# A change to a kernel

A Trainium2 kernel in raw Bass. Each change is traced through the code before it is run; then its result is given, and at the end why.

## The inputs

The reference program's inputs, by name, type and shape:

~~~text
L0_attn_x: float32 [8, 512, 128]
L0_attn_Wq: float32 [128, 128]
L0_attn_bq: float32 [128]
L0_attn_Wk: float32 [128, 128]
L0_attn_bk: float32 [128]
L0_attn_Wv: float32 [128, 128]
L0_attn_bv: float32 [128]
L0_attn_Wo: float32 [128, 128]
L0_attn_bo: float32 [128]
L0_ffn_g1: float32 [128]
L0_ffn_be1: float32 [128]
L0_ffn_mix_w: float32 [128, 128]
L0_ffn_mix_b: float32 [128]
L0_ffn_g2: float32 [128]
L0_ffn_be2: float32 [128]
L0_ffn_router_w: float32 [128, 8]
L0_ffn_w1: float32 [8, 128, 512]
L0_ffn_b1: float32 [8, 512]
L0_ffn_w2: float32 [8, 512, 128]
L0_ffn_b2: float32 [8, 128]
L0_c: float32 [8, 128]
L0_wmod: float32 [128, 768]
L1_attn_phase: float32 [4, 128]
L1_attn_Wq: float32 [128, 512]
L1_attn_bq: float32 [512]
L1_attn_Wk: float32 [128, 512]
L1_attn_bk: float32 [512]
L1_attn_Wv: float32 [128, 512]
L1_attn_bv: float32 [512]
L1_attn_Wo: float32 [512, 128]
L1_attn_bo: float32 [128]
L1_ffn_Wqkv: float32 [6, 128, 3072]
L1_ffn_q_scale: float32 [6, 64]
L1_ffn_k_scale: float32 [6, 64]
L1_ffn_Wo: float32 [6, 1024, 128]
L1_ffn_ln_g: float32 [6, 128]
L1_ffn_ln_b: float32 [6, 128]
L1_ffn_W1: float32 [6, 128, 682]
L1_ffn_b1: float32 [6, 682]
L1_ffn_W2: float32 [6, 341, 128]
L1_ffn_b2: float32 [6, 128]
L1_c: float32 [8, 128]
L1_wmod: float32 [128, 768]
~~~

## The kernel

This version passes the check below. Parts that the changes do not touch are left out, as marked.

~~~python
from contextlib import ExitStack
import numpy as np
import concourse.bass as bass
from concourse import mybir
F32 = mybir.dt.float32
BF16 = mybir.dt.bfloat16
ACT = mybir.ActivationFunctionType
ALU = mybir.AluOpType
AX_X = mybir.AxisListType.X
B, T, D = 8, 512, 128
P = 128
TT = T // P
EPS = 1e-5
BANK = 512
NEG = -1e30
H0, HD0 = 16, 8
# ... lines 17 to 19 left out
INNER = H2 * HD2
QK_SCALE = 8.0
DI = 341
PADW = WIN + 1
# ... lines 24 to 31 left out
    half = HD0 // 2
# ... lines 33 to 42 left out
    pick = np.zeros((P, H0, P), f)
# ... lines 44 to 62 left out
    scale = (base[None, :] ** power[:, None]).astype(f)
    scale = np.concatenate([scale, scale], 1)
# ... lines 65 to 77 left out
        self.nc, self.ctx = nc, ctx
    def sb(self, ctx, name, shape, dt=F32):
        return ctx.enter_context(self.nc.sbuf_tensor(name, shape, dt))
    def ps(self, ctx, name, shape, dt=F32):
# ... lines 82 to 84 left out
def prelude(core, A, C):
# ... lines 86 to 92 left out
    S = core
    with ExitStack() as ctx:
# ... lines 95 to 108 left out
        with nc.Block() as block:
            @block.sync
            def _(sp):
                for g in range(4):
                    sp.dma_start(xt[:, 8 * g:8 * g + 8, :],
                                 A["L0_attn_x"].rearrange("b t d -> (b t) d")[1024 * g:1024 * g + 1024, :]
                                 .rearrange("(n p) d -> p n d", p=P)).then_inc(loaded, 16)
                for n, ap in (("L0_attn_bk", S.bq[:, 1:2]), ("L0_attn_bq", S.bq[:, 0:1]), ("L0_attn_bo", S.bo0[:, :])):
                    sp.dma_start(ap, column(A[n])).then_inc(small, 16)
                sp.dma_start(S.bv0[:, :], across(A["L0_attn_bv"])).then_inc(small, 16)
                sp.wait_ge(loaded, 64)
                sp.wait_ge(small, 16 * NSMALL)
            @block.gpsimd
            def _(pool):
                pool.dma_start(S.pick[:, :, :].rearrange("p h m -> p (h m)"), C["pick"]).then_inc(cast, 16)
                pool.dma_start(S.identb[:, :], C["ident"]).then_inc(cast, 16)
                pool.memset(S.xa[:, :, 0:PADW], 0.0)
                pool.memset(S.xb[:, :, 0:PADW], 0.0)
                pool.wait_ge(cast, 32)
            @block.tensor
            def _(pe):
# ... lines 130 to 142 left out
                for l in range(2):
                    for j in range(6):
                        at = (l * 6 + j) * B
                        mm = pe.matmul(pm[:, 1, at:at + B], wmod[:, l, P * j:P * j + P], sct[:, l, :],
# ... lines 147 to 198 left out
def norm_stage(core, source, target, scale, shift, batches=B):
    nc, S = core.nc, core
# ... lines 201 to 204 left out
    def stage(before):
        with ExitStack() as ctx:
# ... lines 207 to 209 left out
            with nc.Block() as block:
# ... lines 211 to 225 left out
                def _(act):
                    act.preload_act_table_set("natural_log_exp_and_others")
                    for r in range(batches // U):
# ... lines 229 to 234 left out
                        for u in range(U):
# ... lines 236 to 239 left out
                            act.activation(work[:, u, :], work[:, u, :], ACT.Exp, scale=-0.5).then_inc(rstd_ready, 1)
                @block.vector
                def _(dve):
                    for b in range(batches):
                        u = b % U
                        dve.wait_ge(rstd_ready, before + b + 1)
                        dve.tensor_tensor(work[:, u, :], pc[:, u, :], work[:, u, :], ALU.mult).then_inc(scaled, 1)
                        dve.wait_ge(scaled, before + b + 1)
                        dve.tensor_scalar(target(b), work[:, u, :], scale(b), shift(b), ALU.mult, ALU.add).then_inc(done, 1)
# ... lines 249 to 266 stand in the diff
        mb = core.sb(ctx, "a0_maxparts", [96, T], BF16)
        pt = core.sb(ctx, "a0_probs", [P, 4, T])
        os_ = core.sb(ctx, "a0_o", [P, 2, T])
        rc = core.sb(ctx, "a0_rsum", [P, TT, GH])
        on = core.sb(ctx, "a0_onorm", [P, TT, P])
        of = core.sb(ctx, "a0_of", [P, T])
        tx = core.sb(ctx, "a0_tx", [P, T])
        ring = core.ps(ctx, "a0_ring", [P, 4, BANK])
        og = core.ps(ctx, "a0_og", [P, 2, BANK])
# ... lines 276 to 405 stand in the diff
                    dve.wait_ge(sm["part_step"], k + 1)
                    dve.tensor_tensor(rem[:, 0, :], t2[0:H0, :], mb[0:H0, :], ALU.subtract).then_inc(sm["part_step"], 1)
                    dve.wait_ge(sm["part_step"], k + 2)
                    dve.tensor_copy(mid[:, :], rem[:, 0, :]).then_inc(sm["part_step"], 1)
                    dve.wait_ge(sm["part_step"], k + 3)
                    dve.tensor_copy(mb[32:32 + H0, :], mid[:, :]).then_inc(sm["part_step"], 1)
# ... lines 412 to 417 stand in the diff
                        dve.reciprocal(rc[:, :, :], t[:, :, :, HD0]).then_inc(sm["onorm_step"], 1)
                        dve.wait_ge(sm["onorm_step"], b * 8 + 2 * g + 2)
                        o = on[:, :, GH * HD0 * g:GH * HD0 * (g + 1)].rearrange("p c (j d) -> p c j d", j=GH)
                        dve.tensor_tensor(o, t[:, :, :, 0:HD0], rc[:, :, :].unsqueeze(3).broadcast_to([P, TT, GH, HD0]),
                                          ALU.mult).then_inc(sm["onorm_step"], 1)
                    dve.wait_ge(sm["y_done"], b + 1)
                    dve.tensor_scalar(tx[:, :], t2[:, :], S.bo0[:, 0:1], S.mod[:, 0, 2, bass.ds(b, 1)], ALU.add,
# ... lines 425 to 430 stand in the diff
    with ExitStack() as ctx:
        w = core.sb(ctx, "mix_w", [P, P])
        bias = core.sb(ctx, "mix_b", [P, 1])
        tmp = core.sb(ctx, "mix_tmp", [P, 4, T])
        pm = core.ps(ctx, "mix_ps", [P, 4, BANK])
        with nc.Block() as block:
            @block.sync
            def _(sp):
                sp.dma_start(w[:, :], A["L0_ffn_mix_w"]).then_inc(loaded, 16)
                sp.dma_start(bias[:, :], column(A["L0_ffn_mix_b"])).then_inc(loaded, 16)
            @block.tensor
            def _(pe):
                pe.wait_ge(loaded, 32)
                for b in range(B):
                    if b >= 4:
                        pe.wait_ge(step, b - 3)
                    pe.matmul(pm[:, b % 4, :], w[:, :], S.xa[:, b, PADW:], start=True, stop=True).then_inc(mixed, 1)
            @block.vector
            def _(dve):
                dve.wait_ge(loaded, 32)
                for b in range(B):
                    dve.wait_ge(mixed, b + 1)
                    dve.scalar_tensor_tensor(out=tmp[:, b % 4, :], in0=pm[:, b % 4, :], scalar=bias[:, 0:1],
                                             in1=S.xa[:, b, PADW:], op0=ALU.add, op1=ALU.add).then_inc(step, 1)
                    dve.wait_ge(step, b + 1)
                    dve.tensor_tensor(S.h[:, b, :], S.h[:, b, :], tmp[:, b % 4, :], ALU.add).then_inc(done, 1)
def router_stage(core, A, comb, b1t, b2t):
    nc, S = core.nc, core
    loaded = core.sem("rt_loaded")
    logits, biases, step = core.sem("rt_logits"), core.sem("rt_biases"), core.sem("rt_step")
    exp_done, turned, taken = core.sem("rt_exp"), core.sem("rt_turned"), core.sem("rt_taken")
    zeroed = core.sem("rt_zeroed")
    N = B * TT
    with ExitStack() as ctx:
# ... lines 465 to 469 left out
        mx, sm = core.sb(ctx, "rt_max", [P, N]), core.sb(ctx, "rt_sum", [P, N])
# ... lines 471 to 473 left out
        parts = core.sb(ctx, "rt_parts", [P, N, 96])
        pl = core.ps(ctx, "rt_pl", [P, BANK])
        pb = core.ps(ctx, "rt_pb", [P, BANK])
        pt = core.ps(ctx, "rt_pt", [P, 4, BANK])
        with nc.Block() as block:
            @block.sync
            def _(sp):
                sp.dma_start(w[:, :], A["L0_ffn_router_w"]).then_inc(loaded, 16)
                sp.dma_start(b1[:, :], A["L0_ffn_b1"].rearrange("e (c p) -> (e c) p", p=P)).then_inc(loaded, 16)
                sp.dma_start(b2[:, :], A["L0_ffn_b2"]).then_inc(loaded, 16)
                sp.dma_start(low[:, :], A["lower"]).then_inc(loaded, 16)
            @block.tensor
            def _(pe):
                pe.wait_ge(loaded, 64)
                for n in range(N):
                    b, c = n // TT, n % TT
                    mm = pe.matmul(pl[:, E0 * n:E0 * n + E0], S.xa[:, b, PADW + P * c:PADW + P * c + P], w[:, :],
# ... lines 491 to 502 left out
            def _(act):
                act.preload_act_table_set("natural_log_exp_and_others")
                act.wait_ge(step, 2)
                act.activation(pr[:, :, :], pr[:, :, :], ACT.Exp).then_inc(exp_done, 1)
                for b in range(B):
                    act.wait_ge(turned, b + 1)
                    act.activation(comb[:, b, :], pt[0:96, b % 4, :], ACT.Identity).then_inc(taken, 1)
            @block.gpsimd
            def _(pool):
                pool.memset(parts[:, :, :], 0.0).then_inc(zeroed, 1)
# ... lines 513 to 556 left out
def experts_stage(core, comb, w1, w2, b1t, b2t):
    nc, S = core.nc, core
    FC = F0 // P
    NH = E0 * FC
    sm = {n: core.sem("ex_" + n) for n in "h_done h_ready y_done c_done c_ready y_ready acc_ready x_ready".split()}
    with ExitStack() as ctx:
        hs = core.sb(ctx, "ex_hs", [P, 2 * FC, T])
# ... lines 564 to 567 left out
        py = core.ps(ctx, "ex_py", [P, 2, BANK])
        pc = core.ps(ctx, "ex_pc", [P, 2, BANK])
        with nc.Block() as block:
            @block.tensor
            def _(pe):
                pe.wait_ge(S.experts_loaded, 32)
                with pe.Fori(0, B) as b:
# ... lines 575 to 583 left out
                    def down(e):
                        pe.wait_ge(sm["y_ready"], b * E0 + e + 1)
                        for f in range(FC):
                            n = e * FC + f
                            pe.wait_ge(sm["h_ready"], b * NH + n + 5)
                            mm = pe.matmul(py[:, e % 2, :], w2[:, e, f, :], hs[:, n % (2 * FC), :], start=(f == 0),
# ... lines 590 to 597 left out
            def _(act):
# ... lines 599 to 601 left out
                with act.Fori(0, B) as b:
                    for e in range(E0):
# ... lines 604 to 611 left out
                        act.activation(cs[:, e % 2, :], pc[:, e % 2, :], ACT.Identity).then_inc(sm["c_ready"], 1)
            @block.vector
            def _(dve):
                dve.sem_inc(sm["y_ready"], 2)
                dve.sem_inc(sm["y_done"], 2)
                dve.sem_inc(sm["x_ready"], 1)
                with dve.Fori(0, B) as b:
                    for e in range(E0):
                        dve.wait_ge(sm["y_done"], b * E0 + e + 3)
                        dve.wait_ge(sm["c_ready"], b * E0 + e + 3)
                        dve.wait_ge(sm["acc_ready"], b * E0 + e + 1)
                        dve.scalar_tensor_tensor(out=ys[:, e % 2, :], in0=py[:, e % 2, :], scalar=b2t[:, e:e + 1],
                                                 in1=cs[:, e % 2, :], op0=ALU.add, op1=ALU.mult).then_inc(sm["y_ready"], 1)
                    dve.wait_ge(sm["acc_ready"], b * E0 + E0 + 2)
                    dve.scalar_tensor_tensor(out=S.xr[:, b, :], in0=acc[:, :], scalar=S.mod[:, 0, 5, bass.ds(b, 1)],
                                             in1=S.xr[:, b, :], op0=ALU.mult, op1=ALU.add).then_inc(sm["x_ready"], 1)
            @block.gpsimd
            def _(pool):
                pool.sem_inc(sm["acc_ready"], 2)
                with pool.Fori(0, B) as b:
                    pool.wait_ge(sm["x_ready"], b + 1)
                    for e in range(E0):
                        pool.wait_ge(sm["y_ready"], b * E0 + e + 3)
                        if e:
# ... lines 636 to 642 stand in the diff
        w2 = core.sb(ctx, "moe_w2", [P, E0, F0 // P, P])
        comb = core.sb(ctx, "moe_comb", [96, B, T], BF16)
        b1t, b2t = core.sb(ctx, "moe_b1", [P, 32]), core.sb(ctx, "moe_b2", [P, 8])
        gb = core.sb(ctx, "moe_norms", [P, 4])
        S.experts_loaded, gains = core.sem("experts_loaded"), core.sem("gains_loaded")
        with nc.Block() as block:
            @block.sync
            def _(sp):
                for i, n in enumerate(("g1", "be1", "g2", "be2")):
                    sp.dma_start(gb[:, i:i + 1], column(A["L0_ffn_" + n])).then_inc(gains, 16)
                sp.dma_start(w1[:, :, :], A["L0_ffn_w1"].rearrange("e d f -> d e f")).then_inc(S.experts_loaded, 16)
                sp.dma_start(w2[:, :, :, :], A["L0_ffn_w2"].rearrange("e (c p) d -> p e c d", p=P)).then_inc(S.experts_loaded, 16)
# ... lines 655 to 660 stand in the diff
        router_stage(core, {**A, "lower": C["lower"]}, comb, b1t, b2t)
        experts_stage(core, comb, w1, w2, b1t, b2t)
def attention1(core, A, C):
    nc, S = core.nc, core
    sm = {n: core.sem("a1_" + n) for n in ("loaded loaded_cast trig_step trig_ready sin_done hs_ready proj_done act_ready dve_ready s_done v_done "
                                           "max_ready sub_ready exp_done sum_ready rsum_ready norm_ready t_done t_ready "
                                           "v_ready o_done o_ready y_done gated x_ready start setup").split()}
    NB = T // TB
    NG = NB // 4
    SCALE = float(HD1) ** -0.5
    TWO_PI = 2 * np.pi
    TP_HI = float(np.float32(6.28125))
    TP_LO = float(TWO_PI - 6.28125)
    MAGIC = 1.5 * 2.0 ** 23
    with ExitStack() as ctx:
# ... lines 676 to 687 left out
        hs = core.sb(ctx, "a1_hs", [P, T])
# ... lines 689 to 693 left out
        at = core.sb(ctx, "a1_pt", [P, 2, 4, P])
        mx, su, rs = (core.sb(ctx, "a1_" + n, [P, 2, 4]) for n in ("max", "sum", "rsum"))
        ot = core.sb(ctx, "a1_o", [P, H1, T])
        tx = core.sb(ctx, "a1_tx", [P, T])
        ring = core.ps(ctx, "a1_ring", [P, 4, BANK])
        ps = core.ps(ctx, "a1_s", [P, 2, BANK])
        po = core.ps(ctx, "a1_po", [P, BANK])
        py = core.ps(ctx, "a1_py", [P, BANK])
        with nc.Block() as block:
# ... lines 703 to 722 left out
                    pool.tensor_copy(hs[:, :], S.h[:, b, :]).then_inc(sm["hs_ready"], 1)
# ... lines 724 to 730 left out
            def _(pe):
                pe.wait_ge(sm["loaded"], NLOAD)
                pe.wait_ge(sm["setup"], 1)
                pe.sem_inc(sm["v_done"], 1)
                pe.sem_inc(sm["t_done"], 2)
                with pe.Fori(0, B) as b:
# ... lines 737 to 748 left out
                    def scores(g):
# ... lines 750 to 755 left out
                        for i in range(4):
                            for part in range(2):
                                mm = pe.matmul(ps[:, g % 2, P * i:P * i + P],
# ... lines 759 to 764 left out
                        for h in range(H1):
                            for i in range(4):
                                at_ = TB * (4 * g + i)
                                mm = pe.matmul(ring[TB * h:TB * h + TB, g % 2, P * i:P * i + P], hs[:, at_:at_ + TB],
# ... lines 769 to 777 left out
                    def weighted(g):
# ... lines 779 to 781 left out
                        for i in range(4):
                            mm = pe.matmul(po[:, P * i:P * i + P], vs[:, g % 2, i, :], at[:, g % 2, i, :], start=True, stop=True)
# ... lines 784 to 793 left out
                    for j in range(H1):
                        mm = pe.matmul(py[:, :], wo[:, j, :], ot[:, :, :].rearrange("p h (r j) -> p h r j", j=H1)[:, :, :, j],
# ... lines 796 to 825 left out
                dve.sem_inc(sm["v_ready"], 1)
                dve.sem_inc(sm["sub_ready"], 2)
                dve.sem_inc(sm["o_ready"], 1)
                dve.sem_inc(sm["x_ready"], 1)
# ... lines 830 to 832 left out
                dve.sem_inc(sm["y_done"], 1)
# ... lines 834 to 870 left out
                            dve.tensor_reduce(mx[:, i, :], S4, AX_X, ALU.max).then_inc(sm["max_ready"], 1)
# ... lines 872 to 895 left out
                    dve.tensor_tensor(S.xr[:, b, :], S.xr[:, b, :], tx[:, :], ALU.add).then_inc(sm["x_ready"], 1)
NPAIR = H2 // 2
NT = B * TT
NW = P // WIN
class LocalAttention:
# ... lines 901 to 904 left out
        self.core = core
        self.sm = {n: core.sem("la_" + n) for n in self.NAMES}
        self.xs_ready = [core.sem("la_xs%d_ready" % i) for i in range(TT)]
        sb = lambda name, shape, dt=F32: core.sb(ctx, "la_" + name, shape, dt)
# ... lines 909 to 917 left out
        self.sq, self.t1, self.t2 = (self.work[:, i, :, :] for i in range(3))
# ... lines 919 to 925 left out
        self.mx, self.su, self.rs = (sb(n, [P, 2, NPAIR]) for n in ("max", "sum", "rsum"))
# ... lines 927 to 930 left out
        nc, S, sm = self.core.nc, self.core, self.sm
# ... lines 932 to 934 left out
            def _(sp):
                for i, n in enumerate(("cos2", "sin2")):
                    sp.dma_start(self.rope[:, i, :, :, :].rearrange("p t k d -> p (t k d)"), C[n]).then_inc(loaded, 16)
                sp.wait_ge(loaded, 32)
            @block.gpsimd
            def _(pool):
                pool.dma_start(self.maskf[:, :, :].rearrange("p n m -> p (n m)"), C["mask2"]).then_inc(cast, 16)
                pool.memset(self.qb[:, :, :, :].rearrange("p a b c -> p (a b c)"), 0.0)
                pool.memset(self.pb[:, :, :, :, :, :].rearrange("p a b c d e -> p (a b c d e)"), 0.0)
                pool.memset(self.kt[:, 0, :, 0:WIN], 0.0)
                pool.wait_ge(cast, 16)
            @block.vector
            def _(dve):
                dve.wait_ge(cast, 16)
                dve.tensor_copy(self.mask[:, :, :, :], self.maskf[:, :, :].unsqueeze(2).broadcast_to([P, 2, NPAIR, 2 * WIN])).then_inc(ready, 1)
                for n in ("qkn_ready", "cos_ready", "o_taken", "add_ready"):
                    dve.sem_inc(sm[n], 2)
                for n in ("proj_done", "s_done", "pt_done", "o_done", "y_done", "pt_taken", "x_ready", "sin_ready", "ssmax_ready",
                          "rn_ready", "pn_ready", "v_taken", "turn_done"):
                    dve.sem_inc(sm[n], 4)
    def layer(self, layer, weights_count, src, dst, A):
        nc, S, sm = self.core.nc, self.core, self.sm
# ... lines 957 to 967 left out
        with ExitStack() as ctx:
            pa = S.ps(ctx, "la_pa", [P, 4, BANK])
            ring = S.ps(ctx, "la_ring", [P, 4, BANK])
            with nc.Block() as block:
                @block.tensor
                def _(pe):
                    def project(n, b, i, k):
                        if k == 0:
                            pe.wait_ge(me.xs_ready[i], 32 * (layer * B + b) + 32)
                            pe.wait_ge(sm["x_ready"], G(n) + 1)
                        pe.wait_ge(sm["sin_ready"], 2 * G(n - 1) + k + 1 + 4)
                        for half in range(2):
                            at = INNER * k + BANK * half
                            mm = pe.matmul(pa[:, 2 * k + half, :], me.xs[:, i, WIN:], me.wqkv[:, at:at + BANK], start=True, stop=True)
                        mm.then_inc(sm["proj_done"], 1)
# ... lines 983 to 1204 left out
                def _(dve):
# ... lines 1206 to 1224 left out
                    def rope(n, i, k):
# ... lines 1226 to 1232 left out
                        t2 = me.t2[:, k, :].rearrange("p (h d) -> p h d", h=H2)
# ... lines 1234 to 1248 left out
                        dve.tensor_reduce(me.mx[:, u, :], sc, AX_X, ALU.max).then_inc(sm["max_ready"], 1)
# ... lines 1250 to 1259 left out
                    def add_x(n, b, i):
                        dve.wait_ge(sm["y_done"], G(n) + 1 + 4)
                        at = slice(PADW + P * i, PADW + P * i + P)
                        dve.tensor_tensor(dst[:, b, at], pa[:, 0, 0:P], src[:, b, at], ALU.add).then_inc(sm["x_ready"], 1)
# ... lines 1264 to 1291 left out
def ffn_layer(core, F, layer, src, dst):
    nc, S, sm = core.nc, core, F.sm
    NC = 3
    sizes = [P, P, DI - 2 * P]
    with ExitStack() as ctx:
        pa = core.ps(ctx, "ff_pa", [P, NC, BANK])
        pg = core.ps(ctx, "ff_pg", [P, NC, BANK])
        py = core.ps(ctx, "ff_py", [P, 2, BANK])
        with nc.Block() as block:
# ... lines 1301 to 1307 left out
            def _(pe):
                def one(b, u):
# ... lines 1310 to 1317 left out
                    for c in range(NC):
                        pe.wait_ge(sm["h_ready"], NC * G(b) + c + 4)
                        mm = pe.matmul(py[:, u, :], F.w2[0:sizes[c], c, :], F.hs[0:sizes[c], u, c, :], start=(c == 0),
# ... lines 1321 to 1324 left out
            def _(act):
                def one(b, u):
                    for c in range(NC):
                        act.wait_ge(sm["gate_done"], NC * G(b) + c + 1)
                        act.wait_ge(sm["h_ready"], NC * G(b) + c + 1)
                        act.activation(F.gl[0:sizes[c], c, :], pg[0:sizes[c], c, :], ACT.Gelu,
                                       bias=F.b1[0:sizes[c], 3 + c:4 + c]).then_inc(sm["gelu_ready"], 1)
                act.preload_act_table_set("gelu_and_others")
                loop(act, one)
            @block.vector
            def _(dve):
                def one(b, u):
                    dve.wait_ge(sm["y_done"], G(b) + 1)
                    for c in range(NC):
                        dve.wait_ge(sm["a_done"], NC * G(b) + c + 1)
                        dve.wait_ge(sm["gelu_ready"], NC * G(b) + c + 4)
                        dve.scalar_tensor_tensor(out=F.hs[0:sizes[c], u, c, :], in0=pa[0:sizes[c], c, :],
                                                 scalar=F.b1[0:sizes[c], c:c + 1], in1=F.gl[0:sizes[c], c, :],
                                                 op0=ALU.add, op1=ALU.mult).then_inc(sm["h_ready"], 1)
                    dve.wait_ge(sm["y_done"], G(b) + 3)
                    dve.scalar_tensor_tensor(out=dst[:, b, PADW:], in0=py[:, u, :], scalar=F.b2[:, 0:1],
                                             in1=src[:, b, PADW:], op0=ALU.add, op1=ALU.add).then_inc(sm["x_ready"], 1)
                loop(dve, one)
class FeedForward:
    def __init__(self, core, ctx, work):
        self.sm = {n: core.sem("ff_" + n) for n in "gate_done a_done gelu_ready h_ready y_done x_ready shifted".split()}
        sb = lambda name, shape: core.sb(ctx, "ff_" + name, shape)
# ... lines 1352 to 1354 left out
        self.hs = flat[:, 0:6 * T].rearrange("p (u c t) -> p u c t", u=2, c=3)
        self.gl = flat[:, 6 * T:9 * T].rearrange("p (c t) -> p c t", c=3)
def shift_stage(core, F, layer, src):
    nc, S = core.nc, core
    with nc.Block() as block:
        @block.vector
        def _(dve):
            for b in range(B):
                dve.tensor_copy(S.h[0:64, b, :], src[0:64, b, PADW:])
        @block.scalar
# ... lines 1365 to 1371 stand in the diff
    with ExitStack() as ctx:
        L = LocalAttention(core, ctx)
        F = FeedForward(core, ctx, L.work)
        def load_attention(sp, l):
# ... lines 1376 to 1388 left out
        norm_stage(S, lambda b: S.xr[:, b, :], lambda b: S.xa[:, b, PADW:],
                   lambda b: S.mod[:, 1, 4, b:b + 1], lambda b: S.mod[:, 1, 3, b:b + 1])(5 * B)
        L.setup(A, C)
        norm = norm_stage(core, lambda b: S.h[:, b, :], lambda b: S.h[:, b, :], lambda b: F.lnp[:, 0:1], lambda b: F.lnp[:, 1:2])
        with nc.Block() as block:
            @block.sync
            def _(sp):
                load_attention(sp, 0)
            @block.vector
            def _(dve):
                for n, k in (("gelu_ready", 3), ("h_ready", 3), ("x_ready", 2), ("y_done", 2)):
                    dve.sem_inc(F.sm[n], k)
        with nc.Fori(0, DEPTH) as layer:
            with nc.Block() as block:
                @block.sync
                def _(sp):
                    with nc.allow_non_contiguous_dma("small vectors turned onto the partitions"):
                        load_feedforward(sp, layer)
# ... lines 1407 to 1409 left out
                def _(sp):
                    sp.wait_ge(S.weights_f, 160 * layer + 160)
                    load_attention(sp, (layer + 1) % DEPTH)
# ... lines 1413 to 1415 left out
        with nc.Block() as block:
            @block.sync
            def _(sp):
                sp.wait_ge(S.weights_a, 64 * DEPTH + 64)
            @block.vector
            def _(dve):
# ... lines 1422 to 1428 stand in the diff
        S.xr = S.sb(ctx, "xr", [P, B, T])
        S.h = S.sb(ctx, "h", [P, B, T])
        S.xa = S.sb(ctx, "xa", [P, B, XW])
        S.xb = S.sb(ctx, "xb", [P, B, XW])
        S.ident, S.mean, S.center = (S.sb(ctx, n, [P, P]) for n in ("ident", "mean", "center"))
        S.identb = S.sb(ctx, "identb", [P, P], BF16)
        S.mod = S.sb(ctx, "mod", [P, 2, 6, B])
        S.eps = S.sb(ctx, "eps", [P, 1])
        S.half_range = S.sb(ctx, "half_range", [P, 1])
        l0 = ctx.enter_context(ExitStack())
        S.cos0, S.sin0 = (S.sb(l0, n, [P, T]) for n in ("cos0", "sin0"))
        S.swap0, S.headmask0 = S.sb(l0, "swap0", [P, P]), S.sb(l0, "headmask0", [P, H0])
        S.pick = S.sb(l0, "pick", [P, H0, P], BF16)
        S.bq = S.sb(l0, "bq", [P, 4])
        S.bo0 = S.sb(l0, "bo0", [P, 1])
        S.bv0 = S.sb(l0, "bv0", [P, P])
        S.w0 = S.sb(l0, "w0", [P, 6, P])
        S.norms = 0
        S.norm_sems = [S.sem("norm_" + n) for n in ("centered", "squared", "var", "ln", "rstd", "scaled", "done")]
        S.constants_set = S.sem("constants_set")
        with nc.Block() as block:
            @block.vector
            def _(dve):
                dve.memset(S.eps[:, :], EPS).then_inc(S.constants_set, 1)
# ... lines 1453 to 1468 stand in the diff
    with ExitStack() as ctx:
        px = core.ps(ctx, "out_px", [P, 4, BANK])
        xt = core.sb(ctx, "out_tokens", [P, B, T])
        with nc.Block() as block:
            @block.tensor
            def _(pe):
                for n in range(B):
                    if n >= 4:
                        pe.wait_ge(taken, n - 3)
                    for c in range(TT):
                        tr = pe.transpose(px[:, n % 4, P * c:P * c + P], src[:, n, P * c:P * c + P], S.ident[:, :])
                    tr.then_inc(turned, 1)
            @block.scalar
            def _(act):
                for n in range(B):
                    act.wait_ge(turned, n + 1)
                    act.activation(xt[:, n, :], px[:, n % 4, :], ACT.Identity).then_inc(taken, 1)
            @block.sync
            def _(sp):
                for n in range(B):
                    sp.wait_ge(taken, n + 1)
                    sp.dma_start(out[n].rearrange("(c p) d -> p c d", p=P),
                                 xt[:, n, :].rearrange("p (c d) -> p c d", c=TT)).then_inc(stored, 16)
                sp.wait_ge(stored, 16 * B)
# ... lines 1493 to 1515 left out
~~~

## The check

Each version is built for the chip and then run in the instruction-level simulator with its race detector on. The run must end, and the outputs must be finite and agree with the reference within bounds. A version can fail by a data race, a semaphore race, a deadlock, NaN or inf, wrong values, a read of memory that it has not written, or a refusal by the build. The simulator fills memory that was never written with NaN and refuses most reads of bytes that still belong to an earlier tile.

## Change 1, to the kernel above

~~~diff
--- before.py
+++ after.py
@@ -249,18 +249,26 @@
     return stage
 def attention0(core):
     nc, S = core.nc, core
-    names = ("proj_done rope_step q_ready v_done v_ready kmask_ready score_done max_ready maxt_done part_step gated "
-             "st_done exp_done pv_done o_ready ot_done onorm_step of_done of_ready y_done x_ready hs_ready "
-             "start").split()
+    names = ("proj_done rope_step q_ready parts_step v_done v_ready rep_done rep_taken score_done max_ready maxt_done "
+             "part_step rows_ready gated st_done exp_done pv_done o_ready ot_done onorm_step of_done of_ready y_done "
+             "x_ready hs_ready zeroed sel_ready").split()
     sm = {n: core.sem("a0_" + n) for n in names}
     NS = H0 * TT
+    NE = NS // 2
     GH = 4
+    NP = 3
+    KR = NP * NP * HD0
+    MR = 96
+    KM = MR + NP
     with ExitStack() as ctx:
         hs = core.sb(ctx, "a0_hs", [P, T])
         ta, tb = core.sb(ctx, "a0_ta", [P, 2, T]), core.sb(ctx, "a0_tb", [P, 2, T])
         qk = core.sb(ctx, "a0_qk", [P, 2, T])
+        rest = core.sb(ctx, "a0_rest", [P, 2, T])
+        parts = core.sb(ctx, "a0_parts", [P, NP, 2, T], BF16)
+        sel = core.sb(ctx, "a0_sel", [P, 2, NP, H0, KR], BF16)
+        qs = core.sb(ctx, "a0_stacked", [P, 2, H0, T], BF16)
         vv = core.sb(ctx, "a0_v", [P, TT, H0, 32])
-        km = core.sb(ctx, "a0_km", [P, H0, T])
         mx = core.sb(ctx, "a0_max", [P, TT, H0])
         rem = core.sb(ctx, "a0_rem", [H0, 2, T])
         mid = core.sb(ctx, "a0_mid", [H0, T], BF16)
@@ -276,130 +284,181 @@
         t1 = core.ps(ctx, "a0_t1", [P, BANK])
         t2 = core.ps(ctx, "a0_t2", [P, BANK])
         with nc.Block() as block:
-            def copy_out(act, b, g):
-                act.wait_ge(sm["pv_done"], b * NS + 16 * g + 16)
-                if g >= 2:
-                    act.wait_ge(sm["ot_done"], b * 4 + g - 1)
-                act.activation(os_[:, g % 2, :], og[:, g % 2, :], ACT.Identity).then_inc(sm["o_ready"], 1)
-            def maxima(dve, b, h):
-                for c in range(TT):
-                    n = h * TT + c
-                    dve.wait_ge(sm["score_done"], b * NS + n + 1)
-                    dve.tensor_reduce(mx[:, c, h:h + 1], ring[:, n % 4, :], AX_X, ALU.max, negate=True).then_inc(sm["max_ready"], 1)
+            def sequences(eng, one):
+                with eng.Fori(0, B - 1) as b:
+                    one(b, False)
+                one(B - 1, True)
+            def head_of(n):
+                return n // (GH * TT), n // GH % TT, n % GH
             @block.gpsimd
             def _(pool):
-                pool.memset(vv[:, :, :, :].rearrange("p c h m -> p (c h m)"), 0.0).then_inc(sm["start"], 1)
-                pool.wait_ge(sm["start"], 1)
-                pool.memset(vv[:, :, :, HD0:HD0 + 1], 1.0).then_inc(sm["start"], 1)
-                pool.memset(mb[:, :], 0.0).then_inc(sm["start"], 1)
-                with pool.Fori(0, B) as b:
+                pool.memset(vv[:, :, :, :].rearrange("p c h m -> p (c h m)"), 0.0).then_inc(sm["zeroed"], 1)
+                pool.wait_ge(sm["zeroed"], 1)
+                pool.memset(vv[:, :, :, HD0:HD0 + 1], 1.0).then_inc(sm["zeroed"], 1)
+                pool.wait_ge(sm["zeroed"], 2)
+                pool.memset(qs[64:P, :, :, :].rearrange("p x h t -> p (x h t)"), 0.0).then_inc(sm["zeroed"], 1)
+                pool.wait_ge(sm["zeroed"], 3)
+                pool.memset(qs[MR:KM, 1, :, :].rearrange("p h t -> p (h t)"), 1.0).then_inc(sm["zeroed"], 1)
+                pool.wait_ge(sm["zeroed"], 4)
+                pool.tensor_copy(hs[:, :], S.h[:, 0, :]).then_inc(sm["hs_ready"], 1)
+                with pool.Fori(0, B - 1) as b:
                     pool.wait_ge(sm["v_done"], b + 1)
-                    pool.tensor_copy(hs[:, :], S.h[:, b, :]).then_inc(sm["hs_ready"], 1)
+                    pool.tensor_copy(hs[:, :], S.h[:, b + 1, :]).then_inc(sm["hs_ready"], 1)
+            @block.sync
+            def _(sp):
+                def rows(b, last):
+                    sp.wait_ge(sm["part_step"], b * 6 + 6)
+                    for i in range(NP):
+                        sp.dma_start(qs[MR + i:MR + i + 1, 0, :, :],
+                                     mb[32 * i:32 * i + H0, :]).then_inc(sm["rows_ready"], 16)
+                sequences(sp, rows)
             @block.tensor
             def _(pe):
-                pe.sem_inc(sm["v_done"], 1)
-                with pe.Fori(0, B) as b:
-                    pe.wait_ge(sm["hs_ready"], b + 1)
-                    pe.wait_ge(sm["exp_done"], b * NS + 1)
-                    for i, w in enumerate((0, 4, 1, 5)):
-                        pe.matmul(ring[:, i, :], S.w0[:, w, :], hs[:, :], start=True, stop=True).then_inc(sm["proj_done"], 1)
+                def project(b, i):
+                    if i == 0:
+                        pe.wait_ge(sm["hs_ready"], b + 1)
+                    else:
+                        pe.wait_ge(sm["rope_step"], b * 4 + i)
+                    pe.matmul(t2[:, :], S.w0[:, (0, 4, 1, 5)[i], :], hs[:, :], start=True, stop=True).then_inc(sm["proj_done"], 1)
+                def one(b, last):
                     pe.wait_ge(sm["onorm_step"], b * 8 + 1)
                     for c in range(TT):
                         mm = pe.matmul(t1[:, P * c:P * c + P], hs[:, P * c:P * c + P], S.w0[:, 2, :], start=True, stop=True)
                     mm.then_inc(sm["v_done"], 1)
-                    for n in range(NS):
-                        h, c = n // TT, n % TT
-                        if c == 0:
-                            pe.wait_ge(sm["kmask_ready"], b * H0 + h + 1)
-                        if n >= 4:
-                            pe.wait_ge(sm["max_ready"], b * NS + n - 3)
-                        pe.matmul(ring[:, n % 4, :], qk[:, 0, P * c:P * c + P], km[:, h, :], start=True,
-                                  stop=True).then_inc(sm["score_done"], 1)
-                    pe.wait_ge(sm["max_ready"], b * NS + NS)
+                    def stack(h):
+                        if h == 0:
+                            pe.wait_ge(sm["parts_step"], b * 4 + 4)
+                            pe.wait_ge(sm["o_ready"], b * 4 + 1)
+                        else:
+                            pe.wait_ge(sm["rep_taken"], b * H0 + h)
+                        for x in range(2):
+                            for i in range(NP):
+                                mm = pe.matmul(og[0:KR, x, :], sel[:, x, i, h, :], parts[:, i, x, :], start=(i == 0),
+                                               stop=(i == NP - 1))
+                        mm.then_inc(sm["rep_done"], 1)
+                    def largest(h):
+                        pe.wait_ge(sm["rep_taken"], b * H0 + h + 1)
+                        for c in range(TT):
+                            n = h * TT + c
+                            if n >= 4 and n % 2 == 0:
+                                pe.wait_ge(sm["max_ready"], b * NE + (n - 4) // 2 + 1)
+                            pe.matmul(ring[:, n % 4, :], qs[0:KR, 0, h, P * c:P * c + P], qs[0:KR, 1, h, :], start=True,
+                                      stop=True).then_inc(sm["score_done"], 1)
+                    pe.wait_ge(sm["exp_done"], b * NE + 1)
+                    for h in range(H0 + 1):
+                        if h < H0:
+                            stack(h)
+                        if h:
+                            largest(h - 1)
+                    pe.wait_ge(sm["max_ready"], b * NE + NE)
                     pe.wait_ge(sm["x_ready"], b + 1)
                     for c in range(TT):
                         tr = pe.transpose(t2[0:H0, P * c:P * c + P], mx[:, c, :], S.ident[:, :])
                     tr.then_inc(sm["maxt_done"], 1)
-                    pe.wait_ge(sm["part_step"], b * 6 + 6)
+                    pe.wait_ge(sm["rows_ready"], b * 16 * NP + 16 * NP)
                     def scores(n):
-                        h, c = n // TT, n % TT
-                        if n >= 4:
-                            pe.wait_ge(sm["exp_done"], b * NS + n - 2)
-                        pe.matmul(ring[:, n % 4, :], km[:, h, P * c:P * c + P], qk[:, 0, :], start=True, stop=False)
-                        pe.matmul(ring[:, n % 4, :], S.pick[0:96, h, :], mb[:, :], start=False,
-                                  stop=True).then_inc(sm["st_done"], 1)
+                        g, c, j = head_of(n)
+                        if n >= 4 and n % 2 == 0:
+                            pe.wait_ge(sm["exp_done"], b * NE + (n - 4) // 2 + 2)
+                        pe.matmul(ring[:, n % 4, :], qs[0:KM, 1, GH * g + j, P * c:P * c + P], qs[0:KM, 0, GH * g + j, :],
+                                  start=True, stop=True).then_inc(sm["st_done"], 1)
                     def weighted(n):
-                        h, c = n // TT, n % TT
-                        g, j = h // GH, h % GH
-                        pe.wait_ge(sm["exp_done"], b * NS + n + 2)
+                        g, c, j = head_of(n)
+                        pe.wait_ge(sm["exp_done"], b * NE + n // 2 + 2)
+                        if n == 0:
+                            pe.wait_ge(sm["v_ready"], b + 1)
                         if g >= 2 and n % (GH * TT) == 0:
-                            pe.wait_ge(sm["o_ready"], b * 4 + g - 1)
-                        pe.matmul(og[32 * j:32 * j + 32, g % 2, :], vv[:, c, h, :], pt[:, n % 4, :], start=(c == 0),
+                            pe.wait_ge(sm["o_ready"], b * 4 + g)
+                        pe.matmul(og[32 * j:32 * j + 32, g % 2, :], vv[:, c, GH * g + j, :], pt[:, n % 4, :], start=(c == 0),
                                   stop=(c == TT - 1)).then_inc(sm["pv_done"], 1)
                     def turn_out(g):
-                        pe.wait_ge(sm["o_ready"], b * 4 + g + 1)
+                        pe.wait_ge(sm["o_ready"], b * 4 + g + 2)
                         if g:
                             pe.wait_ge(sm["onorm_step"], b * 8 + 2 * g + 1)
                         for c in range(TT):
                             tr = pe.transpose(t1[:, P * c:P * c + P], os_[:, g % 2, P * c:P * c + P], S.ident[:, :])
                         tr.then_inc(sm["ot_done"], 1)
-                    LAG = 2
+                    LAG = 4
                     for n in range(NS + LAG):
                         if n < NS:
                             scores(n)
                         if n >= LAG:
                             weighted(n - LAG)
-                        if n % (GH * TT) == 6 and n > GH * TT:
+                        if n % (GH * TT) == 8 and n > GH * TT:
                             turn_out(n // (GH * TT) - 1)
+                        if not last and n in (5, 9, 13, 17):
+                            project(b + 1, n // 4 - 1)
                     turn_out(3)
                     pe.wait_ge(sm["onorm_step"], b * 8 + 9)
+                    if not last:
+                        pe.wait_ge(sm["rope_step"], b * 4 + 8)
                     for c in range(TT):
                         tr = pe.transpose(t2[:, P * c:P * c + P], on[:, c, :], S.ident[:, :])
                     tr.then_inc(sm["of_done"], 1)
                     pe.wait_ge(sm["of_ready"], b + 1)
                     pe.matmul(t2[:, :], S.w0[:, 3, :], of[:, :], start=True, stop=True).then_inc(sm["y_done"], 1)
+                for i in range(4):
+                    project(0, i)
+                pe.wait_ge(sm["zeroed"], 4)
+                pe.wait_ge(sm["sel_ready"], 7)
+                sequences(pe, one)
             @block.scalar
             def _(act):
+                def one(b, last):
+                    def copy_out(g):
+                        act.wait_ge(sm["pv_done"], b * NS + GH * TT * (g + 1))
+                        if g >= 2:
+                            act.wait_ge(sm["ot_done"], b * 4 + g - 1)
+                        act.activation(os_[:, g % 2, :], og[:, g % 2, :], ACT.Identity).then_inc(sm["o_ready"], 1)
+                    for h in range(H0):
+                        act.wait_ge(sm["rep_done"], b * H0 + h + 1)
+                        act.activation(qs[0:KR, :, h, :], og[0:KR, :, :], ACT.Identity).then_inc(sm["rep_taken"], 1)
+                    for m in range(NE):
+                        act.wait_ge(sm["st_done"], b * NS + 2 * m + 2)
+                        if m >= 2:
+                            act.wait_ge(sm["pv_done"], b * NS + 2 * m - 2)
+                        s = 2 * m % 4
+                        act.activation(pt[:, s:s + 2, :], ring[:, s:s + 2, :], ACT.Exp,
+                                       scale=float(HD0) ** -0.5).then_inc(sm["exp_done"], 1)
+                        if m % 8 == 3 and m > 8:
+                            copy_out(m // 8 - 1)
+                    copy_out(3)
+                    act.wait_ge(sm["of_done"], b + 1)
+                    act.activation(of[:, :], t2[:, :], ACT.Identity).then_inc(sm["of_ready"], 1)
                 act.preload_act_table_set("natural_log_exp_and_others")
                 act.sem_inc(sm["exp_done"], 1)
-                with act.Fori(0, B) as b:
-                    for n in range(NS):
-                        act.wait_ge(sm["st_done"], b * NS + n + 1)
-                        if n >= 4:
-                            act.wait_ge(sm["pv_done"], b * NS + n - 3)
-                        act.activation(pt[:, n % 4, :], ring[:, n % 4, :], ACT.Exp,
-                                       scale=float(HD0) ** -0.5).then_inc(sm["exp_done"], 1)
-                        if n % 16 == 5 and n > 16:
-                            copy_out(act, b, n // 16 - 1)
-                    copy_out(act, b, 3)
-                    act.wait_ge(sm["of_done"], b + 1)
-                    act.activation(of[:, :], t2[:, :], ACT.Identity).then_inc(sm["of_ready"], 1)
+                act.sem_inc(sm["o_ready"], 1)
+                act.wait_ge(sm["zeroed"], 4)
+                sequences(act, one)
             @block.vector
             def _(dve):
-                dve.sem_inc(sm["onorm_step"], 1)
-                dve.sem_inc(sm["x_ready"], 1)
-                dve.wait_ge(sm["start"], 3)
-                with dve.Fori(0, B) as b:
+                def prepare(b):
                     for i in range(2):
-                        dve.wait_ge(sm["proj_done"], b * 4 + 2 * i + 1)
-                        dve.scalar_tensor_tensor(out=ta[:, i, :], in0=ring[:, 2 * i, :], scalar=S.bq[:, i:i + 1],
-                                                 in1=S.cos0[:, :], op0=ALU.add, op1=ALU.mult).then_inc(sm["rope_step"], 1)
-                        dve.wait_ge(sm["proj_done"], b * 4 + 2 * i + 2)
-                        dve.scalar_tensor_tensor(out=tb[:, i, :], in0=ring[:, 2 * i + 1, :], scalar=S.bq[:, 2 + i:3 + i],
-                                                 in1=S.sin0[:, :], op0=ALU.add, op1=ALU.mult).then_inc(sm["rope_step"], 1)
-                        dve.wait_ge(sm["rope_step"], b * 4 + 2 * i + 2)
-                        dve.tensor_tensor(qk[:, i, :], ta[:, i, :], tb[:, i, :], ALU.add).then_inc(sm["q_ready"], 1)
-                    dve.wait_ge(sm["v_done"], b + 2)
+                        for half, (table, out) in enumerate(((S.cos0, ta), (S.sin0, tb))):
+                            dve.wait_ge(sm["proj_done"], b * 4 + 2 * i + half + 1)
+                            at = 2 * half + i
+                            dve.scalar_tensor_tensor(out=out[:, i, :], in0=t2[:, :], scalar=S.bq[:, at:at + 1], in1=table[:, :],
+                                                     op0=ALU.add, op1=ALU.mult).then_inc(sm["rope_step"], 1)
+                    dve.wait_ge(sm["rope_step"], b * 4 + 4)
+                    dve.tensor_tensor(qk[:, :, :], ta[:, :, :], tb[:, :, :], ALU.add).then_inc(sm["q_ready"], 1)
+                    dve.wait_ge(sm["q_ready"], b + 1)
+                    dve.tensor_copy(parts[:, 0, :, :], qk[:, :, :]).then_inc(sm["parts_step"], 1)
+                    dve.wait_ge(sm["parts_step"], b * 4 + 1)
+                    dve.tensor_tensor(rest[:, :, :], qk[:, :, :], parts[:, 0, :, :], ALU.subtract).then_inc(sm["parts_step"], 1)
+                    dve.wait_ge(sm["parts_step"], b * 4 + 2)
+                    dve.tensor_copy(parts[:, 1, :, :], rest[:, :, :]).then_inc(sm["parts_step"], 1)
+                    dve.wait_ge(sm["parts_step"], b * 4 + 3)
+                    dve.tensor_tensor(parts[:, 2, :, :], rest[:, :, :], parts[:, 1, :, :], ALU.subtract).then_inc(sm["parts_step"], 1)
+                def one(b, last):
+                    dve.wait_ge(sm["v_done"], b + 1)
                     dve.tensor_tensor(vv[:, :, :, 0:HD0], t1[:, :].rearrange("p (c h d) -> p c h d", c=TT, h=H0),
                                       S.bv0[:, :].rearrange("p (h d) -> p h d", h=H0).unsqueeze(1).broadcast_to([P, TT, H0, HD0]),
                                       ALU.add).then_inc(sm["v_ready"], 1)
-                    dve.wait_ge(sm["q_ready"], b * 2 + 2)
-                    for h in range(H0):
-                        dve.tensor_scalar(km[:, h, :], qk[:, 1, :], S.headmask0[:, h:h + 1], None,
-                                          ALU.mult).then_inc(sm["kmask_ready"], 1)
-                        if h:
-                            maxima(dve, b, h - 1)
-                    maxima(dve, b, H0 - 1)
+                    for m in range(NE):
+                        h, c = m // 2, m % 2 * 2
+                        dve.wait_ge(sm["score_done"], b * NS + 2 * m + 2)
+                        dve.tensor_reduce(mx[:, c:c + 2, h], ring[:, 2 * m % 4:2 * m % 4 + 2, :], AX_X, ALU.max,
+                                          negate=True).then_inc(sm["max_ready"], 1)
                     dve.wait_ge(sm["maxt_done"], b + 1)
                     k = b * 6
                     dve.tensor_copy(mb[0:H0, :], t2[0:H0, :]).then_inc(sm["part_step"], 1)
@@ -412,6 +471,8 @@
                     dve.tensor_tensor(rem[:, 1, :], rem[:, 0, :], mid[:, :], ALU.subtract).then_inc(sm["part_step"], 1)
                     dve.wait_ge(sm["part_step"], k + 5)
                     dve.tensor_copy(mb[64:64 + H0, :], rem[:, 1, :]).then_inc(sm["part_step"], 1)
+                    if not last:
+                        prepare(b + 1)
                     for g in range(4):
                         dve.wait_ge(sm["ot_done"], b * 4 + g + 1)
                         t = t1[:, :].rearrange("p (c j m) -> p c j m", c=TT, j=GH)
@@ -425,6 +486,19 @@
                                       ALU.mult).then_inc(sm["gated"], 1)
                     dve.wait_ge(sm["gated"], b + 1)
                     dve.tensor_tensor(S.xr[:, b, :], S.xr[:, b, :], tx[:, :], ALU.add).then_inc(sm["x_ready"], 1)
+                dve.sem_inc(sm["onorm_step"], 1)
+                dve.sem_inc(sm["x_ready"], 1)
+                dve.memset(sel[:, :, :, :, :].rearrange("p x i h m -> p (x i h m)"), 0.0).then_inc(sm["sel_ready"], 1)
+                dve.wait_ge(sm["sel_ready"], 1)
+                heads = S.identb[:, :].rearrange("p (h d) -> p h d", h=H0).unsqueeze(2).broadcast_to([P, H0, NP, HD0])
+                for i in range(NP):
+                    for x in range(2):
+                        block_rows = sel[:, x, i, :, :].rearrange("p h (a c d) -> p h a c d", a=NP, c=NP)
+                        rows = block_rows[:, :, i, :, :] if x == 0 else block_rows[:, :, :, i, :]
+                        dve.tensor_copy(rows, heads).then_inc(sm["sel_ready"], 1)
+                prepare(0)
+                dve.wait_ge(sm["zeroed"], 2)
+                sequences(dve, one)
 def mix_stage(core, A):
     nc, S = core.nc, core
     loaded, mixed, step, done = core.sem("mix_loaded"), core.sem("mix_done"), core.sem("mix_step"), core.sem("mix_added")
@@ -636,7 +710,7 @@
                             pool.wait_ge(sm["acc_ready"], b * E0 + e + 2)
                         pool.tensor_tensor(acc[:, :], acc[:, :] if e else S.h[:, b, :], ys[:, e % 2, :],
                                            ALU.add).then_inc(sm["acc_ready"], 1)
-def ffn0(core, A, C):
+def ffn0(core, A, C, upto):
     nc, S = core.nc, core
     with ExitStack() as ctx:
         w1 = core.sb(ctx, "moe_w1", [P, E0, F0])
@@ -655,6 +729,8 @@
                 sp.wait_ge(gains, 64)
         norm_stage(core, lambda b: S.xr[:, b, :], lambda b: S.h[:, b, :],
                    lambda b: S.mod[:, 0, 4, b:b + 1], lambda b: S.mod[:, 0, 3, b:b + 1])(B)
+        if upto < 4:
+            return
         norm_stage(core, lambda b: S.h[:, b, :], lambda b: S.xa[:, b, PADW:], lambda b: gb[:, 0:1], lambda b: gb[:, 1:2])(2 * B)
         mix_stage(core, A)
         norm_stage(core, lambda b: S.h[:, b, :], lambda b: S.xa[:, b, PADW:], lambda b: gb[:, 2:3], lambda b: gb[:, 3:4])(3 * B)
@@ -1365,7 +1441,7 @@
         def _(act):
             for b in range(B):
                 act.activation(S.h[64:P, b, :], src[64:P, b, PADW - 1:PADW - 1 + T], ACT.Identity)
-def local_layers(core, A, C):
+def local_layers(core, A, C, upto):
     nc, S = core.nc, core
     S.weights_a, S.weights_f = core.sem("weights_a"), core.sem("weights_f")
     added = core.sem("final_added")
@@ -1422,7 +1498,7 @@
                 for b in range(B):
                     dve.scalar_tensor_tensor(out=S.xr[:, b, :], in0=S.xa[:, b, PADW:], scalar=S.mod[:, 1, 5, b:b + 1],
                                              in1=S.xr[:, b, :], op0=ALU.mult, op1=ALU.add)
-def program(nc, A, C, out):
+def program(nc, A, C, out, upto=99):
     with ExitStack() as ctx:
         nc.disable_value_cache = True
         S = Core(nc, ctx)
@@ -1453,16 +1529,22 @@
                 dve.memset(S.half_range[:, :], float(0.5 * np.log(LN_RANGE))).then_inc(S.constants_set, 1)
                 dve.wait_ge(S.constants_set, 2)
         prelude(S, A, C)
-        norm_stage(S, lambda b: S.xr[:, b, :], lambda b: S.h[:, b, :],
-                   lambda b: S.mod[:, 0, 1, b:b + 1], lambda b: S.mod[:, 0, 0, b:b + 1])(0)
-        attention0(S)
-        ffn0(S, A, C)
+        if upto >= 1:
+            norm_stage(S, lambda b: S.xr[:, b, :], lambda b: S.h[:, b, :],
+                       lambda b: S.mod[:, 0, 1, b:b + 1], lambda b: S.mod[:, 0, 0, b:b + 1])(0)
+        if upto >= 2:
+            attention0(S)
+        if upto >= 3:
+            ffn0(S, A, C, upto)
         l0.close()
-        norm_stage(S, lambda b: S.xr[:, b, :], lambda b: S.h[:, b, :],
-                   lambda b: S.mod[:, 1, 1, b:b + 1], lambda b: S.mod[:, 1, 0, b:b + 1])(4 * B)
-        attention1(S, A, C)
-        local_layers(S, A, C)
-        store(S, out, S.xr)
+        if upto >= 5:
+            norm_stage(S, lambda b: S.xr[:, b, :], lambda b: S.h[:, b, :],
+                       lambda b: S.mod[:, 1, 1, b:b + 1], lambda b: S.mod[:, 1, 0, b:b + 1])(4 * B)
+        if upto >= 6:
+            attention1(S, A, C)
+        if upto >= 7:
+            local_layers(S, A, C, upto)
+        store(S, out, S.h if upto in (1, 3, 5) else S.xr)
 def store(core, out, src):
     nc, S = core.nc, core
     turned, taken, stored = core.sem("out_turned"), core.sem("out_taken"), core.sem("out_stored")
~~~

### Trace

1. Hunks in order.
- Names: adds `parts_step rep_done rep_taken rows_ready zeroed sel_ready`, drops `kmask_ready start`. NE=32, KR=72, MR=96, KM=99.
- Buffers: `km` goes; `rest`, `parts`, `sel`, `qs` come. PSUM stays ring 4 + og 2 + t1 + t2 = 8 banks.
- Pool: memsets of `vv` and `qs`; `hs` prefetched one sequence ahead; the `mb` memset is gone.
- Sync: three SBUF-to-SBUF DMAs per sequence.
- PE: projections move to t2, heads are stacked through og, maxima and scores run in bf16, LAG=4.
- ACT: copies the stacked rows, and Exp covers two banks.
- DVE: `prepare`, paired reductions, building of `sel`.
- `upto` is threaded through `ffn0`, `local_layers`, `program`.

2. Space. New bytes per partition: qs 2·16·512·2 = 32768, sel 2·3·16·72·2 = 13824, parts 6144, rest 4096. `km` returns 32768. Net growth is 24064. The stage's list comes to about 104 KB. Persistent tensors come to about 84 KB if WIN is about 64. The sum of about 188 KB is under the roughly 208 KiB that the Trainium skill's SBUF page gives as usable.

3. Does `sel` select the right rows? `heads` is [P,16,3,8] from the identity. For x=0, `block_rows[:, :, i, :, :]` fills a=i for every c; for x=1, `[:, :, :, i, :]` fills c=i for every a. Stacked row (a,c,d) holds q part a and k part c of row 8h+d, so the 72-row dot product sums all nine part products. `sel_ready` is 1 + 6 = 7, which is PE's wait. `identb` was loaded in the prelude, under `pool.wait_ge(cast, 32)`.

4. Unwritten bytes? `mb` rows 16 to 31 and their like are no longer zeroed, but the full-tile read is also gone; the DMA reads only `mb[32 * i:32 * i + H0, :]`, the 16 rows written by DVE. In `qs`, rows 0–71 come from ACT, 64–127 from the memset, 96–98 of x=1 are ones, and 96–98 of x=0 come from DMA. The read `0:KM` ends at row 98. Rows 64–71 are written twice, and ACT waits `zeroed` 4 first. Pool's overlapping memsets each wait for the previous one. Every read is covered.

5. Row DMAs. The destination is [1,16,512] in one partition, the source [16,512] over 16 partitions; both hold 8192 bf16 elements and both slowest non-unit dims are 16. The destination's later dims step within its partition, as the hardware requires. Whether the builder accepts differing ranks cannot be read here. Three DMAs share `rows_ready`, but PE waits 48(b+1), the full total, and the next trio is issued only after `part_step` 6(b+2), downstream of that wait. No partial count can satisfy it.

6. t2 on the first trip. `project(0,0)` waits hs_ready 1; projections 1 to 3 wait rope_step 1, 2, 3, each after DVE read t2. Weights (0,4,1,5) meet `at` = 0,2,1,3, the former bias order. Mid trip b=3: projections for b=4 sit at n=5,9,13,17, giving i=0..3. The first follows rows_ready 192, hence part_step 24, so both DVE reads of t2 are over. Its successors wait rope_step 17, 18, 19. Before the output transpose PE waits rope_step 3·4+8=20, all four reads done. At b=7 neither happens. The max transpose waits x_ready b+1, after DVE read the projected output. t2 is ordered throughout.

7. `hs`: pool copies sequence b+1 after v_done b+1. Earlier readers on PE are the projections of b, before the V matmul; the PE page says matmuls complete in program order. Pool's seven loop copies plus one give hs_ready 8, and `project(7,0)` waits 8. The V matmul of b+1 then reads that same sequence.

8. Could `parts` be overwritten while PE stacks? `prepare(b+1)` follows DVE's maxt_done b+1, and all sixteen stacks precede that transpose. Inside `prepare`, each dependent read waits rope_step, q_ready or parts_step; parts_step totals 4 per sequence, matching the stack's wait 4b+4. `ta`, `tb`, `qk` and `rest` reuse falls behind those same waits.

9. og. o_ready starts at 1. Stack 0 waits 4b+1, so every copy_out of b−1 is finished. Stack h waits rep_taken 16b+h, after ACT read both banks. `largest(15)` waits 16b+16 before any weighted matmul overwrites og. At g=2, `o_ready` 4b+2 means copy_out(0) is done; at g=3, 4b+3 means copy_out(1). Heads j now interleave accumulation in one bank. Do starts clear one another? The outputs are `32 * j:32 * j + 32`, separate quadrants, and the PSUM page makes the zero region bank × quadrants written. Each head's c=0..3 run survives.

10. Ring during maxima: n=4 waits max_ready 32b+1, freeing banks 0,1; n=6 waits 32b+2 for banks 2,3; n=62 waits 32b+30, m=29, banks 2,3. Even n covers the following odd bank. Reduction m waits score_done 64b+2m+2 and writes two columns of `mx`, shapes [P,2]. A new sequence waits exp_done 32b+1.

11. Ring and pt during Exp: n=4 waits exp_done 32b+2 (m=0); n=62 waits 32b+31 (m=29). Exp m=2 waits pv_done 64b+2, clearing pt 0,1; m=31 waits 64b+60. `weighted(63)` waits 32b+33, the last Exp. Does the pairing deadlock? Scores 4 and 5 need Exp 0; weighted 0 and 1 follow them; Exp 2 needs exactly those. At n=24, turn_out(0) needs copy_out(0), after Exp 11, which needs st 24 and pv 20; PE has issued 25 and 21. At n=40, Exp 19 needs 40 and 36, issued 41 and 37. At n=56, Exp 27 needs 56 and 52, issued 57 and 53. copy_out(2) needs ot_done 4b+1, from n=24. No cycle.

12. t1 and `vv`: V waits onorm_step 8b+1. turn_out(0) overwrites t1 after PE's v_ready wait. turn_out(g) waits 8b+2g+1. DVE reaches onorm only after `prepare(b+1)`, whose projections end at n=17, before turn_out(1) at n=40. DVE waits zeroed 2 before writing `vv`; PE waits 4.

13. Does ACT overwrite `qs`, or DVE `mb`, too early? rep_done of b follows the previous score matmuls in PE order; DVE rewrites `mb` after maxt_done b+2, behind rows_ready. Scores: keys stationary, queries moving, row sum k·q plus the three −max parts, then Exp with the scale. Operands are the three bf16 parts each of q and k, all nine products summed with fp32 accumulation, so numbers stay close.

14. `upto=99` takes every stage, `99 < 4` is false, and the store reads `S.xr`. Semaphores grow by four.

15. No fault was found. The riskiest new access is the DMA into rows 96–98 of `qs`, ordered by `pe.wait_ge(sm["rows_ready"], b * 16 * NP + 16 * NP)`; the remaining doubt is the builder's acceptance of its shapes. The version is expected to pass.

Verdict before the run: it passes the check (chance of passing: 84 in 100).

### Result

The version passed the check.

## Why change 1 passed

A near version failed with a data race:

~~~text
RaceCondition: Serialization hazard (Pool instruction with Q7 core 4 writing SBUF partitions 64-79 then Pool instruction with Q7 core 0 writing SBUF partitions 64-79): the earlier instruction is Pool instruction #10 and engine Pool is only synchronized with Pool instructions through #9 when the current instruction issues; two Q7 cores both reading, or both writing, the same 16 SBUF partitions at the same time can corrupt data and hang the Pool engine (seen on trn2 hardware). Make the Pool engine wait for the earlier instruction's completion before it issues the current one.
Earlier instruction:
[cut]
~~~

From that version to this one:

~~~diff
--- before.py
+++ after.py
@@ -296,4 +296,5 @@
                 pool.wait_ge(sm["zeroed"], 1)
                 pool.memset(vv[:, :, :, HD0:HD0 + 1], 1.0).then_inc(sm["zeroed"], 1)
+                pool.wait_ge(sm["zeroed"], 2)
                 pool.memset(qs[64:P, :, :, :].rearrange("p x h t -> p (x h t)"), 0.0).then_inc(sm["zeroed"], 1)
                 pool.wait_ge(sm["zeroed"], 3)
~~~

The easiest place to break is the start of the Pool block, where consecutive memsets begin at different partitions. The `vv` ones memset starts at partition 0, so Q7 core 4 writes partitions 64 to 79. The next memset, on `qs[64:P, ...]`, starts at 64, so its core 0 writes partitions 64 to 79. The two tensors share no bytes, yet two cores can write the same 16 partitions at once.

The rule comes from the near version's message: Pool must wait for the earlier instruction before issuing such a pair. The Trainium skill's GPSIMD page adds that a core starts instruction N+1 once its own share of N is done, so queue order is no barrier.

The near version lacked only `pool.wait_ge(sm["zeroed"], 2)` between these memsets. The message names Pool instruction #10 with core 4, then core 0, on partitions 64-79, which fits exactly this pair.

The next pair needs the same care: `qs[MR:KM, ...]` starts at 96, where its core 0 meets core 2 of the `qs[64:P, ...]` memset, and it also rewrites those bytes. `pool.wait_ge(sm["zeroed"], 3)` orders it. `pool.wait_ge(sm["zeroed"], 4)` stands before the `hs` copy, which starts at 0 again.

On a chip. No chip run of this version is shown, and a pass in the simulator leaves that open.

The trace in hindsight. The forecast was right, but the real risk was closed only in passing. Step 4 says "Pool's overlapping memsets each wait for the previous one"; that is true of the waits, yet overlap of bytes is not why the wait for 2 matters, since `vv` and `qs` are separate. The core mapping was never examined.

Steps 6 and 9 to 11 carried the ordering of t2, `og`, `ring` and `pt`. The result settles step 5's doubt: the build accepts the [1,16,512] destination with its 16-partition source. Step 2's persistent total assumed WIN, whose value is left out; the pass settles that the kernel fits.

To carry over. When Pool compute instructions start at different partitions, next to each other or not, count each one's Q7 cores from its start partition and check that a completion wait or an explicit drain separates any two cores writing, or both reading, the same 16 partitions, even when the tensors differ.
